# A change to a kernel

A Trainium2 kernel in raw Bass. Each change is traced through the code before it is run; then its result is given, and at the end why.

## The inputs

From the reference program:

~~~python
kernel_name = 'mk_adaln_d2_jaxref_r8_339e1a'
~~~

The reference program's inputs, by name, type and shape:

~~~text
L0_attn_x: float32 [2, 1024, 128]
L0_attn_W_in: float32 [512, 128]
L0_attn_conv_w: float32 [256, 4]
L0_attn_conv_b: float32 [256]
L0_attn_W_x: float32 [96, 256]
L0_attn_W_dt: float32 [256, 64]
L0_attn_b_dt: float32 [256]
L0_attn_A_log: float32 [256, 16]
L0_attn_D_param: float32 [256]
L0_attn_W_out: float32 [128, 256]
L0_ffn_router_w: float32 [8, 128]
L0_ffn_w1: float32 [8, 512, 128]
L0_ffn_b1: float32 [8, 512]
L0_ffn_w2: float32 [8, 128, 512]
L0_ffn_b2: float32 [8, 128]
L0_c: float32 [2, 128]
L0_wmod: float32 [128, 768]
L1_attn_rms_weight: float32 [128]
L1_attn_w_A: float32 [128, 128]
L1_attn_b_A: float32 [128]
L1_attn_w_x: float32 [128, 128]
L1_attn_w_sidegate: float32 [128, 128]
L1_attn_w_output: float32 [128, 128]
L1_attn_w_o: float32 [128, 128]
L1_ffn_router_w: float32 [16, 128]
L1_ffn_router_bias: float32 [16]
L1_ffn_bank_mag: float32 [16, 128, 256]
L1_ffn_bank_freq: float32 [16, 128, 256]
L1_ffn_bank_phase: float32 [16, 256]
L1_ffn_bank_down: float32 [16, 256, 128]
L1_ffn_norm_w: float32 [128]
L1_c: float32 [2, 128]
L1_wmod: float32 [128, 768]
~~~

## The kernel

This version passes the check below. Parts that the changes do not touch are left out, as marked.

~~~python
from contextlib import ExitStack
import concourse.bass as bass
from concourse import mybir
F32 = mybir.dt.float32
BF16 = mybir.dt.bfloat16
I32 = mybir.dt.int32
ALU = mybir.AluOpType
ACT = mybir.ActivationFunctionType
AX = mybir.AxisListType.X
P = 128
BATCH = 2
T = 2048
NTILE = T // P
CHUNK = 512
NCHUNK = T // CHUNK
CT = CHUNK // P
SEQ = T // BATCH
C = 128
DIN = 256
ND = DIN // P
NS = 16
TAPS = 4
PAD = TAPS - 1
R = 64
E0, F0 = 8, 512
E1, H1 = 16, 256
FK0, FK1 = F0 // P, H1 // P
ST0 = (2 * T + E0 * (P - 1)) // P
ST0 += -ST0 % 4
ST1 = (2 * T + E1 * (P - 1)) // P
ST1 += -ST1 % 4
# ... lines 32 to 34 left out
PICKS = 2 * NTILE
GT = 4
NG = ST1 // GT
LN_EPS = 1e-5
RMS_EPS1 = 1e-5
RMS_EPS2 = 1e-6
# ... lines 41 to 46 stand in the diff
TP, C_BANK, Y_BANK = 0, 0, 6
DECAY = (1, 2, 5)
FRONT, BACK = 3, 4
XT1, PA, PX, PS, PG, BK1, XT2, SQ1 = range(8)
SCORE = (SQ1, XT1)
W0, W1 = 3, 4
STEPS = NCHUNK * NS
PAIRS = STEPS // 2
RING = 4
TAB = 96
BRING, CRING = 3, 3
def columns(widths):
    at, out = 0, {}
    for name, w in widths:
        out[name] = slice(at, at + w)
        at += w
    return out, at
V, NVEC = columns([("conv", ND * TAPS), ("convb", ND), ("bdt", ND), ("alog", ND * NS), ("dskip", ND),
                   ("c", 2 * BATCH), ("rmsw", 1), ("ba", 1), ("rw0", E0), ("rw1", E1)])
K, NCONST = columns([("ident", P), ("tri", P), ("sel", NS), ("eiota", E1), ("jiota", ST1),
                     ("reset", E1 * NTILE)])
def adaln_two_layers(nc, x, consts, vecs, w_in, conv_rows, w_x, w_dt, w_out, w1, b1, w2, b2, wmod,
# ... lines 69 to 76 left out
    with ctx:
        start_at = 16512
        top = [start_at]
        def place(name, shape, dt=F32, at=None):
            size = 2 if dt == BF16 else 4
            for s in shape[1:]:
                size *= s
            begin = top[0] if at is None else at
            end = begin + (size + 31) // 32 * 32
            if at is None:
                top[0] = end
            assert end <= 229344, (name, end)
            return nc.alloc_sbuf_tensor_at(name, shape, dt, offset=begin), end
        def put(name, shape, dt=F32):
            return place(name, shape, dt)[0]
        def sem(name):
            return ctx.enter_context(nc.semaphore(name))
# ... lines 94 to 98 left out
        cst = put("cst", [P, NCONST])
        vec = put("vec", [P, NVEC])
        mod = put("mod", [P, 2, BATCH, 6, C])
        tri_b = put("tri_b", [P, P], BF16)
        ones_b = put("ones_b", [P, P], BF16)
        ones_f = put("ones_f", [P, E1])
        stats = put("stats", [P, CT, 6])
        ln_sum = put("ln_sum", [P, NCHUNK, CT])
        ln_dif = put("ln_dif", [P, NCHUNK, CT])
        ln_m2 = put("ln_m2", [P, NCHUNK, CT])
        ln_mean = put("ln_mean", [P, NCHUNK, CT])
        ln_rs = put("ln_rs", [P, NCHUNK, CT])
        NRT = 9
        route_at = top[0]
        route = put("route", [P, NRT, E1 * NTILE])
        mask_b = put("mask_b", [P, E1 * NTILE], BF16)
        m12 = put("m12", [P, 2, NTILE])
        low = put("low", [P, NTILE])
# ... lines 117 to 123 stand in the diff
        sc_wide = put("sc_wide", [P, 2 * BATCH, P])
        zero_s, e = place("zero_s", [P, C], at=sc_at)
        ones_c, e = place("ones_c", [P, P], at=e)
        diag_g, e = place("diag_g", [P, BATCH, P], at=e)
        modT = put("modT", [P, BATCH, 4])
        modT0 = put("modT0", [P, BATCH, 2])
        ln_mv = put("ln_mv", [P, NCHUNK, CT, 2])
        ln_nmr = put("ln_nmr", [P, NCHUNK, CT])
        eps_s = put("eps_s", [P, 4])
        neg_a = put("neg_a", [P, ND, NS])
        hR = put("hR", [P, CHUNK])
        nw_s = put("nw_s", [P, C])
        rb1_s = put("rb1_s", [P, E1])
        xcmp_at = top[0]
        xcmp = put("xcmp", [P, ST1 * E1])
# ... lines 139 to 180 left out
        yT, _ = place("yT", [P, ND, CHUNK], at=route_at + E1 * NTILE * 4)
        softp, e1 = place("softp", [P, ND, CHUNK], at=route_at + E1 * NTILE * 4)
        bc_f, e1 = place("bc_f", [2 * NS, 2, CHUNK], at=e1)
        assert e1 <= route_at + NRT * E1 * NTILE * 4
        dtlow, e1 = place("dtlow", [R, CHUNK], at=xcmp_at)
        assert e1 <= xcmp_at + ST1 * E1 * 4
        m_end = e
        mf_s, e = place("mf_s", [P, E1, 2 * H1], at=m_at)
        phase_s, e = place("phase_s", [P, E1, H1], at=e)
        w_end = e
        down_s, e = place("down_s", [P, E1, FK1, C], at=w_end - E1 * H1 * 4)
# ... lines 192 to 195 left out
        ht0, e = place("ht0", [P, 2, F0], at=e)
        ys0, e = place("ys0", [P, XR, C], at=e)
        y0_at = e
# ... lines 199 to 213 stand in the diff
        wo_s, e = place("wo_s", [P, C], at=e)
        wo_g, e = place("wo_g", [P, BATCH, C], at=e)
        mag, e = place("mag", [P, ST1, H1], at=w_end)
# ... lines 217 to 224 left out
        hold = route[:, 0:2 * GT, :].rearrange("p (q a) h -> p q a h", q=2)
        ps = ctx.enter_context(nc.psum_tensor("ps", [P, 8, CHUNK], F32))
        def bank(b, n=1):
            return ps[:, b, :] if n == 1 else ps[:, b:b + n, :]
        def chunk_of(buf, c):
            at = PAD + c % 2 * CHUNK
            return buf[:, c // 2, at:at + CHUNK]
        def decay_of(g, d):
# ... lines 233 to 245 stand in the diff
        conv_b, b_dt, d_skip = vec[:, V["convb"]], vec[:, V["bdt"]], vec[:, V["dskip"]]
        names = ("in_small in_x in_wmod in_ssm in_w1 in_l1 in_nw in_phase in_down zeros_set h_saved0 h_saved1 mod_silu mod_ps mod_done "
 "consts_b ln_stats ln_rstd h_ready hT_ps hT_sb conv_ps z_ps xc_ready zs_ready dbl_ps dtlow_sb "
 "dt_ps dt_taken softp_done dt_ready bcf_ready b_rows_saved z_raw xc_raw c_ps a_ready bu_ready scan_done prod_ready prod_pool "
 "sum_done y_ready o_ps x_added logit_ps logit_sb neg_ready pad_zeroed "
 "mask_ready rank_ps pick_exp pick_exp_done tiles_ready j_hot_ready p_hot_ready hi_ready lo_ready table_ps rows_ready "
# ... lines 252 to 254 left out
 "o_mix o_sq o_rstd o_final stored act_chain dve_chain pool_chain phase_done w_scaled").split()
        S = {n: sem(n) for n in names}
# ... lines 257 to 264 left out
        def _(sp):
            sp.dma_start(vec[:, :], vecs).then_inc(S["in_small"], 16)
            sp.dma_start(cst[:, :], consts).then_inc(S["in_small"], 16)
# ... lines 268 to 291 left out
            for c in range(NCHUNK):
# ... lines 293 to 295 left out
                for k in range(c * NS // 2, (c + 1) * NS // 2):
# ... lines 297 to 300 left out
                    if k >= CRING:
                        sp.wait_ge(S["prod_pool"], k - CRING + 1)
                    sp.dma_start(c_sb[:, k % CRING, :], b_rows[c, NS + n + 1, :].partition_broadcast(P)).then_inc(c_loaded[k % CRING], 16)
# ... lines 304 to 309 left out
            sp.wait_ge(S["x_added"], NCHUNK)
# ... lines 311 to 327 left out
            sp.wait_ge(S["up_sb1"], ST1 + GT)
# ... lines 329 to 336 left out
        def _(pool):
            chain = [0]
            def then(ins):
                chain[0] += 1
                ins.then_inc(S["pool_chain"], 1)
                pool.wait_ge(S["pool_chain"], chain[0])
            def take_rows(l, j, xl, ahead=XR):
                if j >= ahead:
                    pool.wait_ge(S[f"xt_ps{l}"], j - ahead + 3)
                pool.indirect_dma_start(xl[:, j % XR, :], None, h_dram[l],
                                        bass.IndirectOffsetOnAxis(ap=rows_i[:, 0, j:j + 1], axis=0)).then_inc(loaded[j % XR], 16)
            def put_rows(l, j, ys):
                pool.wait_ge(S[f"dn_sb{l}"], j + 3)
                pool.indirect_dma_start(y_dram[l], bass.IndirectOffsetOnAxis(ap=rows_i[:, 1, j:j + 1], axis=0),
                                        ys[:, j % XR, :], None).then_inc(saved[j % XR], 16)
            def weigh_tiles(l, st):
# ... lines 353 to 364 stand in the diff
            pool.memset(eps_s[:, 3:4], -0.5).then_inc(S["consts_b"], 1)
            pool.memset(eps_s[:, 2:3], (0.1 + PI / 2) / (2 * PI)).then_inc(S["consts_b"], 1)
            pool.wait_ge(S["mod_ps"], 2 * BATCH)
# ... lines 368 to 370 left out
            def inputs(g):
                c, n = divmod(g, NS)
# ... lines 373 to 381 left out
            def products(g):
# ... lines 383 to 387 left out
                nc.gpsimd.tensor_tensor(prod[:, g % RING, :, :], hs[:, g % RING, :, :],
                                        c_sb[:, k % CRING, :].unsqueeze(1).broadcast_to([P, ND, CHUNK]),
                                        ALU.mult).then_inc(S["prod_pool"], 1)
# ... lines 391 to 444 left out
        def _(act):
            chain = [0]
            def then(ins):
                chain[0] += 1
                ins.then_inc(S["act_chain"], 1)
                act.wait_ge(S["act_chain"], chain[0])
# ... lines 451 to 462 left out
            nc.scalar.activation(sc_wide[:, :, :], vec[:, V["c"]].unsqueeze(2).broadcast_to([P, 2 * BATCH, P]), ACT.Silu).then_inc(S["mod_silu"], 1)
# ... lines 464 to 467 left out
            def columns_first(c):
                act.wait_ge(S["hT_ps"], c + 1)
                act.wait_ge(S["pad_zeroed"], 1)
                nc.scalar.activation(chunk_of(hT, c), bank(TP), ACT.Copy).then_inc(S["hT_sb"], 1)
            def z_copy(c, d):
# ... lines 473 to 475 left out
                nc.scalar.activation(zsT[:, c % 2, d, :], bank(z_bank(c, d)), ACT.Copy).then_inc(S["z_raw"], 1)
# ... lines 477 to 489 left out
            def low_and_rows(c):
# ... lines 491 to 494 left out
                nc.scalar.activation(dtlow[:, :], ps[0:R, b, :], ACT.Copy).then_inc(S["dtlow_sb"], 1)
                nc.scalar.activation(bc_f[:, c % 2, :], ps[R:R + 2 * NS, b, :], ACT.Copy).then_inc(S["bcf_ready"], 1)
            def dt_parts(c, d):
# ... lines 498 to 504 left out
                nc.scalar.activation(softp[:, d, :], bank(b), ACT.Abs, bias=b_dt[:, d:d + 1]).then_inc(S["dt_taken"], 1)
            def dt_logs(c, d):
                act.wait_ge(S["dt_taken"], 2 * c + d + 1)
                then(nc.scalar.activation(softp[:, d, :], softp[:, d, :], ACT.Exp, scale=-1.0))
                nc.scalar.activation(bank(dt_bank(d)), softp[:, d, :], ACT.Ln, bias=1.0).then_inc(S["softp_done"], 1)
# ... lines 510 to 518 left out
            def carry_out(g):
                c, n = divmod(g, NS)
                act.wait_ge(S["scan_done"], 2 * g + 2)
                nc.scalar.activation(carry[:, :, n:n + 1], hs[:, g % RING, :, CHUNK - 1:CHUNK], ACT.Copy).then_inc(S["carried"], 1)
# ... lines 523 to 528 left out
            def columns_out(c):
# ... lines 530 to 533 left out
                nc.scalar.activation(hR[:, :], bank(BACK), ACT.Identity, bias=modT0[:, b, 1:2], scale=modT0[:, b, 0:1]).then_inc(S["hT_sb"], 1)
# ... lines 535 to 570 left out
                    after[n](c - 1)
            for n in sorted(after):
                after[n](NCHUNK - 1)
            act.wait_ge(S["pick_exp"], 1)
# ... lines 575 to 583 stand in the diff
            act.sem_inc(S["ht_sb0"], 2)
            def copy_xt(l, xt, j, u):
                act.wait_ge(S[f"xt_ps{l}"], j + 3)
                nc.scalar.activation(xt[:, u, :], ps[:, u, 0:P], ACT.Copy).then_inc(S[f"xt_sb{l}"], 1)
            def relu_ht(j, u):
                act.wait_ge(S["ht_ps0"], j + 3)
                nc.scalar.activation(ht0[:, u, :], bank(4 + u), ACT.Relu).then_inc(S["ht_sb0"], 1)
            copy_xt(0, xt0, 0, 0)
            copy_xt(0, xt0, 1, 1)
            with act.Fori(0, (ST0 - 4) // 4) as i:
# ... lines 594 to 596 left out
            for j in range(ST0 - 4, ST0):
# ... lines 598 to 602 left out
            nc.scalar.activation(mf_s[:, :, H1:2 * H1], mf_s[:, :, H1:2 * H1], ACT.Copy, scale=1.0 / (2 * PI)).then_inc(S["phase_done"], 1)
# ... lines 604 to 611 left out
            def columns_in(c):
# ... lines 613 to 615 left out
                nc.scalar.activation(chunk_of(hT, c), bank(XT1), ACT.Identity, bias=modT[:, b, 1:2], scale=modT[:, b, 0:1]).then_inc(S["hT1"], 1)
                if c:
                    act.wait_ge(S["ss_ps"], c)
                nc.scalar.activation(sq1[:, :], bank(XT1), ACT.Square, bias=modT[:, b, 1:2], scale=modT[:, b, 0:1]).then_inc(S["sq1"], 1)
# ... lines 620 to 623 left out
            def sigmoids(c):
                cs = slice(c * CHUNK, (c + 1) * CHUNK)
                act.wait_ge(S["p4_ps"], 4 * c + 2)
                nc.scalar.activation(sideT[:, cs], bank(PS), ACT.Sigmoid).then_inc(S["p4_side"], 1)
                act.wait_ge(S["p4_ps"], 4 * c + 3)
                nc.scalar.activation(aT[:, cs], bank(PA), ACT.Sigmoid, bias=vec[:, V["ba"]]).then_inc(S["p4_a"], 1)
                act.wait_ge(S["p4_ps"], 4 * c + 4)
                nc.scalar.activation(gateT[:, cs], bank(PG), ACT.Sigmoid).then_inc(S["p4_gate"], 1)
            def columns_router(c):
                b = c // 2
                act.wait_ge(S["t2_ps"], c + 1)
                nc.scalar.activation(chunk_of(hT, c), bank(XT2), ACT.Identity, bias=modT[:, b, 3:4], scale=modT[:, b, 2:3]).then_inc(S["hT2"], 1)
# ... lines 636 to 666 left out
            nc.scalar.activation(route[:, 8, 0:NTILE], route[:, 8, 0:NTILE], ACT.Exp).then_inc(S["pick_exp_done"], 1)
# ... lines 668 to 677 left out
            def group_abs(g, q, last=False, g1=None):
                act.wait_ge(S["theta1"], g + 1)
                for k in range(GT):
# ... lines 681 to 684 left out
                    nc.scalar.activation(fabs[:, q, k, :], ps[:, 2 + k, H1:2 * H1], ACT.Abs).then_inc(S["up_abs1"], 1)
# ... lines 686 to 725 left out
        def _(pe):
            def transposes(c):
# ... lines 728 to 730 left out
                for t in range(CT):
                    last = nc.tensor.transpose(ps[:, TP, t * P:(t + 1) * P], h_tok[:, c * CT + t, :], ident)
                last.then_inc(S["hT_ps"], 1)
            def score_first(c):
                pe.wait_ge(S["hT_sb"], NCHUNK + c + 1)
                for t in range(CT):
                    last = nc.tensor.matmul(ps[:, BACK, t * E1:t * E1 + E0], hR[:, t * P:(t + 1) * P],
                                            vec[:, V["rw0"]], start=True, stop=True)
                last.then_inc(S["logit_ps"], 1)
            def ranks(l, e):
                pe.wait_ge(S["mask_ready"], l + 1)
                n = e * NTILE
                nc.tensor.matmul(ps[:, 1, 0:n], tri_b[:, :], mask_b[:, 0:n], start=True, stop=True)
                nc.tensor.matmul(ps[:, 2, 0:n], ones_b[:, :], mask_b[:, 0:n], start=True, stop=True).then_inc(S["rank_ps"], 1)
            def table(l, st):
                for k in range(2):
# ... lines 747 to 754 stand in the diff
            pe.wait_ge(S["in_small"], 32)
            for lb, (q0, q1) in enumerate(((1, 2), (3, 4), (5, 6), (7, 0))):
                w = wmod_s[:, lb // BATCH, :]
                nc.tensor.matmul(bank(q0), sc_wide[:, lb, :], w[:, 0:CHUNK], start=True, stop=True)
                nc.tensor.matmul(ps[:, q1, 0:2 * C], sc_wide[:, lb, :], w[:, CHUNK:6 * C], start=True, stop=True).then_inc(S["mod_ps"], 1)
            pe.wait_ge(S["mod_done"], 1)
            def z_half(c, d):
# ... lines 762 to 766 left out
                nc.tensor.matmul(bank(z_bank(c, d)), win_s[:, DIN + d * P:DIN + (d + 1) * P], hT[:, b, lo:lo + CHUNK],
                                 start=True, stop=True).then_inc(S["z_ps"], 1)
            def conv(c, d):
# ... lines 770 to 774 left out
                for k in range(TAPS):
                    last = nc.tensor.matmul(bank(conv_bank(c, d)), wconv[:, k, d * P:(d + 1) * P], hT[:, b, lo + k:lo + k + CHUNK],
                                            start=k == 0, stop=k == TAPS - 1)
                last.then_inc(S["conv_ps"], 1)
            def low_rows(c):
                pe.wait_ge(S["xc_ready"], c + 1)
                for d in range(ND):
                    last = nc.tensor.matmul(ps[0:R + 2 * NS, dbl_bank(c), :], wx_s[:, d, :], xcT[:, c % 2, d, :], start=d == 0, stop=d == ND - 1)
                last.then_inc(S["dbl_ps"], 1)
            def dt_rows(c, d):
# ... lines 785 to 787 left out
                elif c >= 2:
                    pe.wait_ge(S["x_added"], c - 1)
                elif c == 1:
                    pe.wait_ge(S["z_raw"], 2)
                nc.tensor.matmul(bank(dt_bank(d)), wdt_s[:, d * P:(d + 1) * P], dtlow[:, :], start=True, stop=True).then_inc(S["dt_ps"], 1)
            def c_row(g):
                c, n = divmod(g, NS)
                if n == 0:
                    pe.wait_ge(S["bcf_ready"], c + 1)
                nc.tensor.matmul(bank(C_BANK), sel_f[:, n // 2, :], bc_f[:, c % 2, :], start=True, stop=True).then_inc(S["c_ps"], 1)
            def add_up(g):
                n = g % NS
                for d in range(ND):
                    last = nc.tensor.matmul(bank(Y_BANK + d), ident, prod[:, g % RING, d, :], start=n == 0, stop=n == NS - 1)
                last.then_inc(S["sum_done"], 1)
            def skip(c, d):
                nc.tensor.matmul(bank(Y_BANK + d), diag_d[:, d, :], xcT[:, c % 2, d, :], start=False, stop=False)
# ... lines 805 to 822 stand in the diff
            before = {0: lambda c: conv(c, 0), 1: lambda c: conv(c, 1), 3: low_rows, 4: lambda c: dt_rows(c, 0),
                      6: lambda c: z_half(c, 0), 7: lambda c: z_half(c, 1)}
            after = {2: project_out, 6: rows_back}
# ... lines 826 to 837 left out
            for b in range(BATCH):
                for i, k in enumerate((CB, SB)):
                    last = nc.tensor.matmul(ps[:, Y_BANK, b * 2 + i:b * 2 + i + 1], mod[:, 0, b, k, :], ident[:, 0:1], start=True, stop=True)
            last.then_inc(S["modT_ps"], 1)
            pe.wait_ge(S["hT_sb"], NCHUNK)
            c_row(0)
            for k in range(PAIRS):
                c, m = divmod(k, NS // 2)
                if m in before and c + 1 < NCHUNK:
                    before[m](c + 1)
                if m == 4 and c + 1 < NCHUNK:
# ... lines 849 to 861 stand in the diff
                    skip(c, m - 5)
                if m == NS // 2 - 1:
                    pe.wait_ge(S["prod_pool"], k + 1)
                    add_up(2 * k + 1)
                if m == NS // 2 - 1 and c:
# ... lines 867 to 870 left out
            ranks(0, E0)
            table(0, ST0)
            for b in range(BATCH):
                for i, k in enumerate((CA, SA, CB, SB)):
                    last = nc.tensor.matmul(ps[:, BACK, b * 4 + i:b * 4 + i + 1], mod[:, 1, b, k, :], ident[:, 0:1], start=True, stop=True)
            last.then_inc(S["modT_ps"], 1)
# ... lines 877 to 880 left out
            def turn_x(l, xl, j, j2, u):
                pe.wait_ge(loaded[u], j2 * 16 + 16 * (ROUND[l] + 1))
                nc.tensor.transpose(ps[:, u % 2, 0:P], xl[:, u, :], ident).then_inc(S[f"xt_ps{l}"], 1)
# ... lines 884 to 888 left out
            def turn_h0(j, u):
                pe.wait_ge(S["up_sb0"], j + 3)
                for k in range(FK0):
                    last = nc.tensor.transpose(ps[:, 4 + u, k * P:(k + 1) * P], hp0[:, u, k * P:(k + 1) * P], ident)
                last.then_inc(S["ht_ps0"], 1)
            def down_rows(l, j, u, n, fk, ht, w, e_n):
# ... lines 895 to 897 left out
                for k in range(fk):
                    last = nc.tensor.matmul(ps[:, 6 + u, 0:C], ht[:, u, k * P:(k + 1) * P],
                                            w[:, bass.ds(e, 1), k, :].rearrange("p a c -> p (a c)"), start=k == 0, stop=k == fk - 1)
                last.then_inc(S[f"dn_ps{l}"], 1)
# ... lines 902 to 904 left out
            pe.wait_ge(S["in_w1"], 16 * (2 * E0 + 2))
# ... lines 906 to 943 left out
            def rows_in(c):
# ... lines 945 to 947 left out
                for t in range(CT):
                    last = nc.tensor.transpose(ps[:, XT1, t * P:(t + 1) * P], h_tok[:, c * CT + t, :], ident)
                last.then_inc(S["t1_ps"], 1)
            def mean_square(c):
# ... lines 952 to 954 left out
                nc.tensor.matmul(bank(SQ1), ones_c[:, :], sq1[:, :], start=True, stop=True).then_inc(S["ss_ps"], 1)
            def project_in(c):
                pe.wait_ge(S["xn1"], c + 1)
                for m, b, free in ((1, PX, "b_gated"), (2, PS, "p4_side"), (0, PA, "p4_a"), (3, PG, "p4_gate")):
                    if c:
                        pe.wait_ge(S[free], c)
                    nc.tensor.matmul(bank(b), w4_s[:, m, :], xnT[:, c, :], start=True, stop=True).then_inc(S["p4_ps"], 1)
            def project_back(c):
# ... lines 963 to 966 left out
                for t in range(CT):
                    nc.tensor.matmul(ps[:, BK1, t * P:(t + 1) * P], gateT[:, c * CHUNK + t * P:c * CHUNK + (t + 1) * P],
                                     wo_g[:, c // 2, :], start=True, stop=False)
                    last = nc.tensor.matmul(ps[:, BK1, t * P:(t + 1) * P], h[:, t * P:(t + 1) * P], diag_g[:, c // 2, :],
                                            start=False, stop=True)
                last.then_inc(S["o1_ps"], 1)
            def rows_router(c):
# ... lines 974 to 976 left out
                for t in range(CT):
                    last = nc.tensor.transpose(ps[:, XT2, t * P:(t + 1) * P], h_tok[:, c * CT + t, :], ident)
                last.then_inc(S["t2_ps"], 1)
            def score_second(c):
                pe.wait_ge(S["hT2"], c + 1)
                pe.wait_ge(S["xn1"], NCHUNK)
                if c >= 2:
                    pe.wait_ge(S["logit_sb"], NCHUNK + c - 1)
                h = chunk_of(hT, c)
                for t in range(CT):
                    last = nc.tensor.matmul(ps[:, SCORE[c % 2], t * E1:(t + 1) * E1], h[:, t * P:(t + 1) * P], vec[:, V["rw1"]], start=True, stop=True)
                last.then_inc(S["logit_ps"], 1)
# ... lines 989 to 1033 left out
            def turn_h1(j, u):
                pe.wait_ge(S["hid1"], j + 1)
                for k in range(FK1):
                    last = nc.tensor.transpose(ps[:, 4 + u, k * P:(k + 1) * P], hd1[:, u, k * P:(k + 1) * P], ident)
                last.then_inc(S["ht_ps1"], 1)
# ... lines 1039 to 1053 left out
        def _(dve):
            chain = [0]
            def then(ins):
                chain[0] += 1
                ins.then_inc(S["dve_chain"], 1)
                dve.wait_ge(S["dve_chain"], chain[0])
# ... lines 1060 to 1098 left out
            def take_logits(l, c, e, b):
# ... lines 1100 to 1106 left out
                ins.then_inc(S["logit_sb"], 1)
                dve.wait_ge(S["logit_sb"], l * NCHUNK + c + 1)
            def best_two(e_n, ts):
                n, nt = e_n * NTILE, ts.stop - ts.start
                def et(r):
                    return route[:, r, 0:n].rearrange("p (e t) -> p e t", t=NTILE)[:, :, ts]
                def te(r):
                    return route[:, r, 0:n].rearrange("p (e t) -> p t e", t=NTILE)[:, ts, :]
                def over_e(a):
                    return a.unsqueeze(1).broadcast_to([P, e_n, nt])
                iota = cst[:, K["eiota"]][:, 0:e_n].unsqueeze(2).broadcast_to([P, e_n, nt])
                for k in range(2):
                    src, best = (0, 3)[k], m12[:, k, ts]
                    then(nc.vector.tensor_reduce(best, te(src), axis=AX, op=ALU.max))
                    then(nc.vector.tensor_tensor(et(4), et(src), over_e(best), ALU.is_equal))
                    then(nc.vector.tensor_scalar(et(4), et(4), -BIG, BIG, ALU.mult, ALU.add))
                    then(nc.vector.tensor_tensor(et(4), et(4), iota, ALU.add))
                    then(nc.vector.tensor_reduce(low[:, ts], te(4), axis=AX, op=ALU.min))
# ... lines 1125 to 1130 stand in the diff
                    return route[:, r, 0:n].rearrange("p (e t) -> p e t", t=NTILE)
                def te(r):
                    return route[:, r, 0:n].rearrange("p (e t) -> p t e", t=NTILE)
                def over_e(a):
                    return a.unsqueeze(1).broadcast_to([P, e_n, NTILE])
                nc.vector.tensor_tensor(mask_b[:, 0:n], route[:, 1, 0:n], route[:, 2, 0:n], ALU.add).then_inc(S["mask_ready"], 1)
                if l == 0:
# ... lines 1138 to 1178 stand in the diff
                dve.wait_ge(S["table_ps"], l + 1)
                then(nc.vector.tensor_copy(picked[:, 0:st], ps[:, 3, st:2 * st]))
                then(nc.vector.scalar_tensor_tensor(out=picked[:, 0:st], in0=ps[:, 3, 0:st], scalar=float(P), in1=picked[:, 0:st],
                                                    op0=ALU.mult, op1=ALU.add))
# ... lines 1183 to 1192 stand in the diff
                    then(nc.vector.tensor_reduce(ssum[:, :], te(8), axis=AX, op=ALU.add))
                    then(nc.vector.reciprocal(wts[:, 0, :], ssum[:, :]))
                    then(nc.vector.tensor_tensor(et(4), et(8), et(2), ALU.mult))
                    then(nc.vector.tensor_reduce(low[:, :], te(4), axis=AX, op=ALU.add))
# ... lines 1197 to 1202 left out
                else:
                    ex = route[:, 8, 0:NTILE]
                    then(nc.vector.tensor_scalar(low[:, :], ex, 1.0, None, ALU.add))
# ... lines 1206 to 1213 stand in the diff
            dve.wait_ge(S["neg_ready"], 1)
            nc.vector.tensor_scalar(neg_a[:, :, :], neg_a[:, :, :], -1.0, None, ALU.mult).then_inc(S["neg_ready"], 1)
            for c in range(NCHUNK):
                dve.wait_ge(S["in_x"], 16 * NCHUNK)
                norm_stats(c)
            for lb, (q0, q1) in enumerate(((1, 2), (3, 4), (5, 6), (7, 0))):
                dve.wait_ge(S["mod_ps"], lb + 1)
                m = mod[:, lb // BATCH, lb % BATCH, :, :].rearrange("p k c -> p (k c)")
                nc.vector.tensor_copy(m[:, 0:CHUNK], bank(q0))
                ins = nc.vector.tensor_copy(m[:, CHUNK:6 * C], ps[:, q1, 0:2 * C])
# ... lines 1224 to 1253 left out
            def scans(g):
                c, n = divmod(g, NS)
                dve.wait_ge(S["bu_ready"], g + 1)
                if g >= RING:
                    dve.wait_ge(S["carried"], carries(g - RING + 1))
                    if g % 2:
                        dve.wait_ge(S["prod_pool"], (g - RING) // 2 + 1)
# ... lines 1261 to 1269 left out
            def products(g):
# ... lines 1271 to 1274 left out
                nc.vector.tensor_tensor(prod[:, g % RING, :, :], hs[:, g % RING, :, :],
                                        bank(C_BANK).unsqueeze(1).broadcast_to([P, ND, CHUNK]),
                                        ALU.mult).then_inc(S["prod_ready"], 1)
            def gate_y(c):
                dve.wait_ge(S["sum_done"], (c + 1) * NS)
                dve.wait_ge(S["zs_ready"], c + 1)
                if c:
                    dve.wait_ge(S["o_ps"], c)
                nc.vector.tensor_tensor(yT[:, :, :], bank(Y_BANK, 2), zsT[:, c % 2, :, :], ALU.mult).then_inc(S["y_ready"], 1)
# ... lines 1284 to 1290 stand in the diff
            after = {2: gate_y, 6: add_x, 9: inverse_std, 15: router_rows}
# ... lines 1292 to 1297 stand in the diff
                if g % 2:
                    products(g - 1)
                if n == 1 and c >= 2:
                    take_logits(0, c - 2, E0, BACK)
                if n in before and c + 1 < NCHUNK:
# ... lines 1303 to 1314 stand in the diff
            ga = mod[:, 1, :, GA, :]
            then(nc.vector.tensor_tensor(wo_g[:, :, :], ga, wo_s[:, :].unsqueeze(1).broadcast_to([P, BATCH, C]), ALU.mult))
            then(nc.vector.tensor_tensor(diag_g[:, :, :], ga, ident.unsqueeze(1).broadcast_to([P, BATCH, P]), ALU.mult))
            dve.wait_ge(S["modT_ps"], 2)
            nc.vector.tensor_copy(modT[:, :, :], ps[:, BACK, 0:BATCH * 4].rearrange("p (b k) -> p b k", k=4)).then_inc(S["prep_done"], 1)
            dve.wait_ge(S["in_w1"], 16 * (2 * E0 + 2))
            dve.sem_inc(S["up_sb0"], 2)
            dve.sem_inc(S["dn_sb0"], 2)
            def at(j):
                return slice(j, j + 1) if isinstance(j, int) else bass.ds(j, 1)
            def expert_of(l, j, n):
                return dve.value_load(tile_i[TAB:TAB + 1, l, at(j)], min_val=0, max_val=n - 1)
            def bias_up(j, u):
                e = expert_of(0, j, E0)
# ... lines 1329 to 1365 left out
            def experts_in(c):
                y = y0[0][:, c * CT:(c + 1) * CT, :]
                xs = x_tok[:, c * CT:(c + 1) * CT, :]
# ... lines 1369 to 1375 left out
            def gated_scan(c):
                cs = slice(c * CHUNK, (c + 1) * CHUNK)
                dve.wait_ge(S["p4_side"], c + 1)
                nc.vector.tensor_tensor(bT[:, cs], bank(PX), sideT[:, cs], ALU.mult).then_inc(S["b_gated"], 1)
# ... lines 1380 to 1385 left out
            def attention_in(c):
                xs = x_tok[:, c * CT:(c + 1) * CT, :]
                dve.wait_ge(S["o1_ps"], c + 1)
                nc.vector.tensor_tensor(xs, xs, bank(BK1).rearrange("p (t c) -> p t c", c=C), ALU.add).then_inc(S["x1_added"], 1)
# ... lines 1390 to 1402 left out
            gated_scan(2)
            attention_in(1)
            gated_scan(3)
# ... lines 1406 to 1411 stand in the diff
            pick(1, E1, ST1)
            dve.wait_ge(S["phase_done"], 2)
            dve.sem_inc(S["up_sb1"], GT)
            def take_up(j, u):
                e = expert_of(1, j, E1)
                js = bass.ds(j, 1)
                dve.wait_ge(S["up_abs1"], j + 1)
                nc.vector.tensor_copy(mag[:, js, :].rearrange("p a h -> p (a h)"), ps[:, 2 + u, 0:H1])
                nc.vector.scalar_tensor_tensor(out=freq[:, js, :].rearrange("p a h -> p (a h)"), in0=ps[:, 2 + u, H1:2 * H1], scalar=0.0,
# ... lines 1421 to 1428 left out
            def turn(g, q):
                gs = bass.ds(g * GT, GT)
                dve.wait_ge(S["theta1"], g + 3)
                nc.vector.tensor_scalar(hold[:, q, :, :], freq[:, gs, :], MAGIC, None, ALU.add).then_inc(S["whole1"], 1)
                dve.wait_ge(S["whole1"], g + 1)
                nc.vector.scalar_tensor_tensor(out=freq[:, gs, :], in0=hold[:, q, :, :], scalar=-MAGIC, in1=freq[:, gs, :],
                                               op0=ALU.add, op1=ALU.subtract).then_inc(S["turned1"], 1)
# ... lines 1436 to 1456 left out
            def copy_ht(j, u):
                dve.wait_ge(S["ht_ps1"], j + 3)
                nc.vector.tensor_copy(ht1[:, u, :], ps[:, 4 + u, 0:H1]).then_inc(S["ht_sb1"], 1)
            def copy_y(j, g, k):
# ... lines 1461 to 1463 left out
                nc.vector.tensor_copy(ys1[:, k, :], ps[:, 6 + k % 2, 0:C]).then_inc(S["dn_sb1"], 1)
# ... lines 1465 to 1481 left out
            nc.vector.tensor_tensor(mod[:, 1, :, GB, :], mod[:, 1, :, GB, :], nw_s[:, :].unsqueeze(1).broadcast_to([P, BATCH, C]),
                                    ALU.mult).then_inc(S["dve_chain"], 1)
# ... lines 1484 to 1494 left out
            dve.wait_ge(S["dve_chain"], chain[0])
# ... lines 1496 to 1553 left out
~~~

## The check

Each version is built for the chip and then run in the instruction-level simulator with its race detector on. The run must end, and the outputs must be finite and agree with the reference within bounds. A version can fail by a data race, a semaphore race, a deadlock, NaN or inf, wrong values, a read of memory that it has not written, or a refusal by the build. The simulator fills memory that was never written with NaN and refuses most reads of bytes that still belong to an earlier tile.

## Change 1, to the kernel above

~~~diff
--- before.py
+++ after.py
@@ -41,6 +41,7 @@
 BIG = 64.0
 LOWEST = -3.0e38
 MAGIC = 1.5 * 2.0 ** 23
+MAGIC_P = P * MAGIC
 TURN = 6.283185
 PI = 3.141592653589793
 SA, CA, GA, SB, CB, GB = range(6)
@@ -117,7 +118,10 @@
         ssum = put("ssum", [P, NTILE])
         rows_i = put("rows_i", [P, 2, ST1], I32)
         wts = put("wts", [P, 2, NTILE])
-        tiles_e = put("tiles_e", [P, 4, E1])
+        tiles_e = put("tiles_e", [P, 2, E1 + 1])
+        minus_m = put("minus_m", [P, E1 + 1])
+        p_next = put("p_next", [P, 1])
+        spare = put("spare", [P, ST1])
         tile_f = put("tile_f", [P, ST1])
         tile_i = put("tile_i", [P, 2, ST1], I32)
         sc_at = top[0]
@@ -199,15 +203,16 @@
         y0 = [None, None]
         y0[0], e = place("y0a", [P, NTILE, C], at=e)
         y0[1], e = place("y0b", [P, NTILE, C], at=e)
-        p_hot, e = place("p_hot", [P, PICKS, P], BF16, at=y0_at)
-        j_rows, e = place("j_rows", [P, PICKS, 2 * ST1], BF16, at=e)
-        j_hot, e = place("j_hot", [P, PICKS, ST1], BF16, at=e)
+        p_hot, e = place("p_hot", [P, 2, P, NTILE], BF16, at=y0_at)
+        j_rows, e = place("j_rows", [P, 2, 2 * ST1, NTILE], BF16, at=e)
+        j_hot, e = place("j_hot", [P, 2, ST1, NTILE], BF16, at=e)
+        p_rep, e = place("p_rep", [P, P, NTILE], BF16, at=e)
+        j_rep, e = place("j_rep", [P, ST1, NTILE], BF16, at=e)
         slot_f, e = place("slot_f", [P, 2, NTILE], at=e)
-        tile_of, e = place("tile_of", [P, 2, NTILE], at=e)
-        row_of, e = place("row_of", [P, 2, NTILE], at=e)
+        slot_m, e = place("slot_m", [P, 2, NTILE], at=e)
+        tile_of, e = place("tile_of", [P, 2, NTILE], BF16, at=e)
+        row_of, e = place("row_of", [P, 2, NTILE], BF16, at=e)
         p_iota, e = place("p_iota", [P, P], at=e)
-        p_next, e = place("p_next", [P, 1], at=e)
-        spare, e = place("spare", [P, ST1], at=e)
         picked, e = place("picked", [P, ST1], at=e)
         rows_f, e = place("rows_f", [P, 2, ST1], at=e)
         w4_s, e = place("w4_s", [P, 4, C], at=e)
@@ -233,13 +238,15 @@
             return bank(DECAY[(2 * g + d) % 3])
         def summed(g):
             c, n = divmod(g, NS)
-            return c * NS + (1 if n == 0 else NS if n == NS - 1 else n if n % 2 == 0 else n + 2)
+            return c * NS + (1 if n == 0 else n + 1 if n >= NS - 3 else n if n % 2 == 0 else n + 2)
         def conv_bank(c, d):
             return FRONT if c else (FRONT, 5)[d]
         def dbl_bank(c):
             return FRONT if c else 7
         def dt_bank(d):
             return (FRONT, BACK)[d]
+        def out_bank(c):
+            return BACK if c + 1 < NCHUNK else FRONT
         def z_bank(c, d):
             return FRONT if c else (FRONT, BACK)[d]
         ident = cst[:, K["ident"]]
@@ -353,12 +360,14 @@
                 for k in range(2):
                     ks = slice(k * NTILE, (k + 1) * NTILE)
                     pool.wait_ge(S["j_hot_ready"], 2 * l + k + 1)
-                    nc.gpsimd.tensor_tensor(j_rows[:, ks, 0:st], j_hot[:, ks, 0:st],
-                                            cst[:, K["jiota"]][:, ks].unsqueeze(2).broadcast_to([P, NTILE, st]),
+                    nc.gpsimd.tensor_tensor(j_rows[:, k, 0:st, :], j_hot[:, k, 0:st, :],
+                                            cst[:, K["jiota"]][:, ks].unsqueeze(1).broadcast_to([P, st, NTILE]),
                                             ALU.mult).then_inc(S["hi_ready"], 1)
                 pool.wait_ge(S["rows_ready"], l + 1)
                 pool.wait_ge(S[f"h_saved{l}"], 16 * (NCHUNK + 1))
             pool.memset(ones_b[:, :], 1.0).then_inc(S["consts_b"], 1)
+            pool.memset(minus_m[:, :], -MAGIC_P)
+            pool.memset(tiles_e[:, :, 0:1], MAGIC_P)
             pool.memset(ones_f[:, :], 1.0).then_inc(S["consts_b"], 1)
             pool.memset(eps_s[:, 0:1], LN_EPS).then_inc(S["consts_b"], 1)
             pool.memset(eps_s[:, 1:2], RMS_EPS2).then_inc(S["consts_b"], 1)
@@ -575,9 +584,8 @@
             nc.scalar.activation(route[:, 8, 0:E0 * NTILE], route[:, 8, 0:E0 * NTILE], ACT.Exp).then_inc(S["pick_exp_done"], 1)
             def weigh_rows(l, st):
                 for k in range(2):
-                    ks = slice(k * NTILE, (k + 1) * NTILE)
                     act.wait_ge(S["j_hot_ready"], 2 * l + k + 1)
-                    nc.scalar.activation(j_rows[:, ks, st:2 * st], j_hot[:, ks, 0:st], ACT.Copy,
+                    nc.scalar.activation(j_rows[:, k, st:2 * st, :], j_hot[:, k, 0:st, :], ACT.Copy,
                                          scale=p_next[:, 0:1]).then_inc(S["lo_ready"], 1)
             weigh_rows(0, ST0)
             act.sem_inc(S["xt_sb0"], 2)
@@ -747,8 +755,9 @@
                     pe.wait_ge(S["hi_ready"], 2 * l + k + 1)
                     pe.wait_ge(S["lo_ready"], 2 * l + k + 1)
                     pe.wait_ge(S["p_hot_ready"], 2 * l + k + 1)
-                    for g in range(k * NTILE, (k + 1) * NTILE):
-                        last = nc.tensor.matmul(ps[:, 3, 0:2 * st], p_hot[:, g, :], j_rows[:, g, 0:2 * st], start=g == 0, stop=g == PICKS - 1)
+                    for t in range(NTILE):
+                        last = nc.tensor.matmul(ps[:, 3, 0:2 * st], p_hot[:, k, :, t], j_rows[:, k, 0:2 * st, t],
+                                                start=k + t == 0, stop=k == 1 and t == NTILE - 1)
                 last.then_inc(S["table_ps"], 1)
             pe.wait_ge(S["mod_silu"], 1)
             pe.wait_ge(S["in_wmod"], 16)
@@ -805,18 +814,20 @@
             def project_out(c):
                 if c + 1 < NCHUNK:
                     pe.wait_ge(S["dt_ready"], 2 * c + 4)
-                if c:
+                if c and c + 1 < NCHUNK:
                     pe.wait_ge(S["logit_sb"], c)
                 pe.wait_ge(S["y_ready"], c + 1)
                 for t in range(CT):
                     for d in range(ND):
-                        last = nc.tensor.matmul(ps[:, BACK, t * P:(t + 1) * P], yT[:, d, t * P:(t + 1) * P],
+                        last = nc.tensor.matmul(ps[:, out_bank(c), t * P:(t + 1) * P], yT[:, d, t * P:(t + 1) * P],
                                                 wout_g[:, c // 2, d, :], start=d == 0, stop=d == ND - 1)
                 last.then_inc(S["o_ps"], 1)
             def rows_back(c):
                 pe.wait_ge(S["xhat1"], c + 1)
                 if c + 2 < NCHUNK:
                     pe.wait_ge(S["dt_ready"], 2 * c + 6)
+                if c + 1 == NCHUNK:
+                    pe.wait_ge(S["logit_sb"], c)
                 for t in range(CT):
                     last = nc.tensor.transpose(ps[:, BACK, t * P:(t + 1) * P], h_tok[:, c * CT + t, :], ident)
                 last.then_inc(S["hT_ps"], 1)
@@ -849,13 +860,16 @@
                     dt_rows(c + 1, 1)
                 if m in after and c:
                     after[m](c - 1)
+                if m == NS // 2 - 1:
+                    pe.wait_ge(S["prod_pool"], k)
+                    add_up(2 * k - 1)
                 pe.wait_ge(S["prod_ready"], k + 1)
                 if k + 1 < PAIRS:
                     c_row(2 * k + 2)
                 if m == 0 and c:
                     pe.wait_ge(S["y_ready"], c)
                 add_up(2 * k)
-                if m:
+                if 0 < m < NS // 2 - 1:
                     pe.wait_ge(S["prod_pool"], k)
                     add_up(2 * k - 1)
                 if m in (5, 6):
@@ -1125,6 +1139,13 @@
                     then(nc.vector.tensor_tensor(et(1 + k), iota, over_e(low[:, ts]), ALU.is_equal))
                     if k == 0:
                         then(nc.vector.scalar_tensor_tensor(out=et(3), in0=et(1), scalar=LOWEST, in1=et(0), op0=ALU.mult, op1=ALU.add))
+            def scales(st):
+                j3 = cst[:, K["jiota"]]
+                p8 = p_iota[:, :].rearrange("p (a b) -> p a b", b=E1)
+                then(nc.vector.scalar_tensor_tensor(out=p8, in0=j3[:, 0:P // E1].unsqueeze(2).broadcast_to([P, P // E1, E1]), scalar=-float(E1),
+                                                    in1=cst[:, K["eiota"]].unsqueeze(1).broadcast_to([P, P // E1, E1]), op0=ALU.mult, op1=ALU.subtract))
+                then(nc.vector.tensor_copy(p_rep[:, :, :], p_iota[:, :].unsqueeze(2).broadcast_to([P, P, NTILE])))
+                then(nc.vector.tensor_scalar(j_rep[:, 0:st, :], j3[:, 0:st].unsqueeze(2).broadcast_to([P, st, NTILE]), float(P), None, ALU.mult))
             def pick(l, e_n, st):
                 n = e_n * NTILE
                 def et(r):
@@ -1138,41 +1159,31 @@
                     nc.vector.tensor_tensor(et(8), et(0), over_e(m12[:, 0, :]), ALU.subtract).then_inc(S["pick_exp"], 1)
                 else:
                     nc.vector.tensor_tensor(route[:, 8, 0:NTILE], m12[:, 1, :], m12[:, 0, :], ALU.subtract).then_inc(S["pick_exp"], 1)
-                p8 = p_iota[:, :].rearrange("p (a b) -> p a b", b=E1)
-                nc.vector.scalar_tensor_tensor(out=p8, in0=cst[:, K["jiota"]][:, 0:P // E1].unsqueeze(2).broadcast_to([P, P // E1, E1]), scalar=float(E1),
-                                               in1=cst[:, K["eiota"]].unsqueeze(1).broadcast_to([P, P // E1, E1]), op0=ALU.mult, op1=ALU.add)
-                then(nc.vector.tensor_reduce(p_next[:, :], cst[:, K["tri"]], axis=AX, op=ALU.add))
-                then(nc.vector.tensor_scalar(p_next[:, :], p_next[:, :], -1.0, float(P), ALU.mult, ALU.add))
-                then(nc.vector.tensor_scalar(spare[:, :], cst[:, K["jiota"]], float(P), float(2 * T), ALU.mult, ALU.add))
-                then(nc.vector.tensor_scalar(spare[:, :], spare[:, :], p_next[:, 0:1], None, ALU.add))
                 dve.wait_ge(S["rank_ps"], l + 1)
-                then(nc.vector.tensor_copy(route[:, 4, 0:n], ps[:, 2, 0:n]))
-                then(nc.vector.tensor_tensor_scan(route[:, 5, 0:n], cst[:, K["reset"]][:, 0:n], route[:, 4, 0:n], 0.0, ALU.mult, ALU.add))
+                then(nc.vector.tensor_tensor_scan(route[:, 5, 0:n], cst[:, K["reset"]][:, 0:n], ps[:, 2, 0:n], 0.0, ALU.mult, ALU.add))
                 tot = route[:, 5, 0:n].rearrange("p (e t) -> p e t", t=NTILE)[:, :, NTILE - 1]
-                then(nc.vector.tensor_scalar(tiles_e[:, 0, 0:e_n], tot, 1.0 / P, 0.5 - 0.5 / P, ALU.mult, ALU.add))
-                then(nc.vector.tensor_scalar(tiles_e[:, 1, 0:e_n], tiles_e[:, 0, 0:e_n], MAGIC, MAGIC, ALU.add, ALU.subtract))
-                then(nc.vector.tensor_tensor_scan(tiles_e[:, 2, 0:e_n], ones_f[:, 0:e_n], tiles_e[:, 1, 0:e_n], 0.0, ALU.mult, ALU.add))
-                then(nc.vector.tensor_tensor(tiles_e[:, 3, 0:e_n], tiles_e[:, 2, 0:e_n], tiles_e[:, 1, 0:e_n], ALU.subtract))
-                then(nc.vector.tensor_scalar(tiles_e[:, 3, 0:e_n], tiles_e[:, 3, 0:e_n], float(P), None, ALU.mult))
-                then(nc.vector.tensor_tensor(route[:, 5, 0:n], route[:, 5, 0:n], route[:, 4, 0:n], ALU.subtract))
-                then(nc.vector.tensor_tensor(route[:, 5, 0:n], route[:, 5, 0:n], ps[:, 1, 0:n], ALU.add))
-                then(nc.vector.tensor_tensor(et(5), et(5), tiles_e[:, 3, 0:e_n].unsqueeze(2).broadcast_to([P, e_n, NTILE]), ALU.add))
-                tiles = cst[:, K["jiota"]][:, 0:st].unsqueeze(1).broadcast_to([P, NTILE, st])
+                then(nc.vector.tensor_scalar(tiles_e[:, 0, 1:e_n + 1], tot, P / 2 - 0.5, MAGIC_P, ALU.add, ALU.add))
+                then(nc.vector.tensor_tensor_scan(tiles_e[:, 1, 0:e_n + 1], minus_m[:, 0:e_n + 1], tiles_e[:, 0, 0:e_n + 1], 0.0, ALU.add, ALU.add))
+                then(nc.vector.tensor_tensor(route[:, 5, 0:n], route[:, 5, 0:n], ps[:, 1, 0:n], ALU.subtract))
+                then(nc.vector.tensor_tensor(et(5), et(5), tiles_e[:, 1, 0:e_n].unsqueeze(2).broadcast_to([P, e_n, NTILE]), ALU.add))
+                two = route[:, 6:8, 0:n]
+                then(nc.vector.tensor_tensor(two, route[:, 1:3, 0:n], route[:, 5, 0:n].unsqueeze(1).broadcast_to([P, 2, n]), ALU.mult))
+                nc.vector.tensor_reduce(slot_f[:, 0, :], te(6), axis=AX, op=ALU.add)
+                then(nc.vector.tensor_reduce(slot_f[:, 1, :], te(7), axis=AX, op=ALU.add))
+                then(nc.vector.tensor_scalar(slot_m[:, :, :], slot_f[:, :, :], 0.5 - P / 2, MAGIC_P, ALU.add, ALU.add))
+                nc.vector.tensor_scalar(tile_of[:, :, :], slot_m[:, :, :], MAGIC_P, None, ALU.subtract)
+                then(nc.vector.scalar_tensor_tensor(out=row_of[:, :, :], in0=slot_m[:, :, :], scalar=-MAGIC_P, in1=slot_f[:, :, :],
+                                                    op0=ALU.add, op1=ALU.subtract))
                 for k in range(2):
-                    ks = slice(k * NTILE, (k + 1) * NTILE)
-                    then(nc.vector.tensor_tensor(route[:, 4, 0:n], route[:, 1 + k, 0:n], route[:, 5, 0:n], ALU.mult))
-                    then(nc.vector.tensor_reduce(slot_f[:, k, :], te(4), axis=AX, op=ALU.add))
-                    then(nc.vector.tensor_scalar(tile_of[:, k, :], slot_f[:, k, :], 1.0 / P, 0.5 / P - 0.5, ALU.mult, ALU.add))
-                    then(nc.vector.tensor_scalar(tile_of[:, k, :], tile_of[:, k, :], MAGIC, MAGIC, ALU.add, ALU.subtract))
-                    nc.vector.tensor_tensor(j_hot[:, ks, 0:st], tiles, tile_of[:, k, :].unsqueeze(2).broadcast_to([P, NTILE, st]),
+                    nc.vector.tensor_tensor(j_hot[:, k, 0:st, :], j_rep[:, 0:st, :], tile_of[:, k, :].unsqueeze(1).broadcast_to([P, st, NTILE]),
                                             ALU.is_equal).then_inc(S["j_hot_ready"], 1)
-                    then(nc.vector.scalar_tensor_tensor(out=row_of[:, k, :], in0=tile_of[:, k, :], scalar=-float(P), in1=slot_f[:, k, :],
-                                                        op0=ALU.mult, op1=ALU.add))
-                    nc.vector.tensor_tensor(p_hot[:, ks, :], p_iota[:, :].unsqueeze(1).broadcast_to([P, NTILE, P]),
-                                            row_of[:, k, :].unsqueeze(2).broadcast_to([P, NTILE, P]), ALU.is_equal).then_inc(S["p_hot_ready"], 1)
+                for k in range(2):
+                    nc.vector.tensor_tensor(p_hot[:, k, :, :], p_rep[:, :, :], row_of[:, k, :].unsqueeze(1).broadcast_to([P, P, NTILE]),
+                                            ALU.is_equal).then_inc(S["p_hot_ready"], 1)
                 cmp = xcmp[TAB:TAB + 1, 0:st * e_n].rearrange("p (j e) -> p j e", e=e_n)
-                then(nc.vector.tensor_tensor(cmp, cst[TAB:TAB + 1, K["jiota"]][:, 0:st].unsqueeze(2).broadcast_to([1, st, e_n]),
-                                             tiles_e[TAB:TAB + 1, 2, 0:e_n].unsqueeze(1).broadcast_to([1, st, e_n]), ALU.is_ge))
+                then(nc.vector.scalar_tensor_tensor(out=cmp, in0=cst[TAB:TAB + 1, K["jiota"]][:, 0:st].unsqueeze(2).broadcast_to([1, st, e_n]),
+                                                    scalar=float(P), in1=tiles_e[TAB:TAB + 1, 1, 1:e_n + 1].unsqueeze(1).broadcast_to([1, st, e_n]),
+                                                    op0=ALU.mult, op1=ALU.is_ge))
                 then(nc.vector.tensor_reduce(tile_f[TAB:TAB + 1, 0:st], cmp, axis=AX, op=ALU.add))
                 then(nc.vector.tensor_scalar(tile_f[TAB:TAB + 1, 0:st], tile_f[TAB:TAB + 1, 0:st], float(e_n - 1), None, ALU.min))
                 nc.vector.tensor_copy(tile_i[TAB:TAB + 1, l, 0:st], tile_f[TAB:TAB + 1, 0:st]).then_inc(S["tiles_ready"], 1)
@@ -1183,10 +1194,9 @@
                 nc.vector.tensor_scalar(rows_f[:, 0, 0:st], picked[:, 0:st], T + 0.5, -float(T), ALU.is_ge, ALU.mult)
                 then(nc.vector.scalar_tensor_tensor(out=rows_f[:, 1, 0:st], in0=picked[:, 0:st], scalar=0.0, in1=spare[:, 0:st],
                                                     op0=ALU.is_equal, op1=ALU.mult))
-                nc.vector.tensor_tensor(rows_f[:, 0, 0:st], rows_f[:, 0, 0:st], picked[:, 0:st], ALU.add)
-                then(nc.vector.scalar_tensor_tensor(out=rows_f[:, 1, 0:st], in0=picked[:, 0:st], scalar=-1.0, in1=rows_f[:, 1, 0:st],
-                                                    op0=ALU.add, op1=ALU.add))
-                nc.vector.tensor_copy(rows_i[:, :, 0:st], rows_f[:, :, 0:st]).then_inc(S["rows_ready"], 1)
+                nc.vector.tensor_tensor(rows_i[:, 0, 0:st], rows_f[:, 0, 0:st], picked[:, 0:st], ALU.add)
+                nc.vector.scalar_tensor_tensor(out=rows_i[:, 1, 0:st], in0=picked[:, 0:st], scalar=-1.0, in1=rows_f[:, 1, 0:st],
+                                               op0=ALU.add, op1=ALU.add).then_inc(S["rows_ready"], 1)
                 dve.wait_ge(S["tiles_ready"], l + 1)
                 dve.wait_ge(S["pick_exp_done"], l + 1)
                 if l == 0:
@@ -1206,8 +1216,7 @@
                     then(nc.vector.reciprocal(wts[:, 0, :], low[:, :]))
                     then(nc.vector.tensor_tensor(wts[:, 1, :], ex, wts[:, 0, :], ALU.mult))
             dve.wait_ge(S["in_small"], 32)
-            nc.vector.tensor_copy(tri_b[:, :], cst[:, K["tri"]]).then_inc(S["dve_chain"], 1)
-            chain[0] += 1
+            then(nc.vector.tensor_scalar(tri_b[:, :], cst[:, K["tri"]], -1.0, 1.0, ALU.mult, ALU.add))
             for d in range(ND):
                 nc.vector.tensor_scalar(diag_d[:, d, :], ident, d_skip[:, d:d + 1], None, ALU.mult)
             nc.vector.tensor_copy(sel_f[:, :, :], cst[0:2 * NS, K["sel"]][:, 0:NS:2].unsqueeze(2).broadcast_to([2 * NS, NS // 2, P]))
@@ -1284,7 +1293,7 @@
             def add_x(c):
                 dve.wait_ge(S["o_ps"], c + 1)
                 xs = x_tok[:, c * CT:(c + 1) * CT, :]
-                nc.vector.tensor_tensor(xs, xs, bank(BACK).rearrange("p (t c) -> p t c", c=C), ALU.add).then_inc(S["x_added"], 1)
+                nc.vector.tensor_tensor(xs, xs, bank(out_bank(c)).rearrange("p (t c) -> p t c", c=C), ALU.add).then_inc(S["x_added"], 1)
                 dve.wait_ge(S["x_added"], c + 1)
                 moments(c, "ln_stats")
             before = {11: lambda c: dt_and_u(c, 0), 12: lambda c: dt_and_u(c, 1)}
@@ -1292,6 +1301,10 @@
             norm_scale(3)
             dt_and_u(0, 0)
             dt_and_u(0, 1)
+            then(nc.vector.tensor_reduce(p_next[:, :], cst[:, K["tri"]], axis=AX, op=ALU.add))
+            then(nc.vector.tensor_scalar(p_next[:, :], p_next[:, :], -1.0, float(P), ALU.mult, ALU.add))
+            then(nc.vector.tensor_scalar(spare[:, :], cst[:, K["jiota"]], float(P), float(2 * T), ALU.mult, ALU.add))
+            then(nc.vector.tensor_scalar(spare[:, :], spare[:, :], p_next[:, 0:1], None, ALU.add))
             for g in range(STEPS):
                 c, n = divmod(g, NS)
                 scans(g)
@@ -1303,12 +1316,14 @@
                     before[n](c + 1)
                 if n in after and c:
                     after[n](c - 1)
+            gate_y(NCHUNK - 1)
             take_logits(0, NCHUNK - 2, E0, BACK)
-            gate_y(NCHUNK - 1)
+            scales(ST0)
             add_x(NCHUNK - 1)
             inverse_std(NCHUNK - 1)
+            best_two(E0, slice(0, NTILE - CT))
             take_logits(0, NCHUNK - 1, E0, BACK)
-            best_two(E0, slice(0, NTILE))
+            best_two(E0, slice(NTILE - CT, NTILE))
             pick(0, E0, ST0)
             dve.wait_ge(S["in_l1"], 32)
             then(nc.vector.tensor_scalar(w4_s[:, :, :], w4_s[:, :, :], vec[:, V["rmsw"]], None, ALU.mult))
@@ -1406,6 +1421,7 @@
             attention_in(2)
             attention_in(3)
             dve.wait_ge(S["in_nw"], 32)
+            scales(ST1)
             for c in range(NCHUNK):
                 take_logits(1, c, E1, SCORE[c % 2])
                 best_two(E1, slice(c * CT, (c + 1) * CT))
~~~

### Trace

1. Hunks in order.
- `MAGIC_P = P * MAGIC`. `tiles_e` becomes [P,2,17]; `minus_m`, `p_next` and `spare` become permanent.
- The `y0_at` overlay: `p_hot`, `j_rows`, `j_hot` with NTILE innermost; new `p_rep`, `j_rep`, `slot_m`; bf16 `tile_of`, `row_of`.
- `summed` remapped; `out_bank` added (BACK, or FRONT for chunk 3).
- Pool: new layout in `weigh_tiles`, two memsets. ACT: new layout in `weigh_rows`.
- PE: `table` strided, `project_out` and `rows_back` waits and bank, `add_up` order at m == 7.
- DVE: `scales`, a new `pick`, int32 written directly to `rows_i`, `tri_b` = 1 - tri, `add_x` bank, `p_next`/`spare` before the scans, a new tail order, `scales(ST1)`.

2. Constants. MAGIC_P = 1.5·2^30, where fp32 spacing is 128. `tot + 63.5 + MAGIC_P`: tot 0 gives 63.5, rounded to 0; tot 1 gives 64.5, to 128; tot 128 gives 191.5, to 128; tot 129 gives 192.5, to 256. That is ceil(tot/128)·128, with no tie for integer tot.

3. Tile scan. Step 0 is (-M + 0) + M = 0. Later steps are (-M + s) + (M + t) with s and t multiples of 128, all exact. So `tiles_e[:,1,e]` is the exclusive base and `[:,1,1:]` the inclusive one. `cmp` compares 128·j >= the inclusive base, equivalent to the old j >= tile count. Element 0 of row 0 comes from the Pool memset; the scan overwrites only row 1, so it is still valid for layer 1.

4. Are those memsets ordered before the DVE reads? They carry no increment, but `ones_f` with `consts_b` and every `prod_pool` increment come later on Pool. A Pool instruction completes only when all eight cores are done, and each core takes its instructions in turn. `scans` waits on `prod_pool` long before `pick`, so the values are in place.

5. Rank. Old: inclusive scan - tile total + triᵀ·mask. New: inclusive scan - (1-tri)ᵀ·mask, and (1-tri)ᵀ·mask = total - triᵀ·mask. Identical. The scan reads `ps[:, 2, 0:n]` as its only PSUM input, and the subtraction only `ps[:, 1]`; each keeps to one PSUM tensor input for VectorE, as the Trainium skill's PSUM page requires.

6. Slots. slot - 63.5 + M: slot 127 gives 63.5, to 0; slot 128 gives 64.5, to 128. `tile_of` is 128·tile, at most 128·47, exact in bf16. `row_of` is -(row), down to -127, exact. `p_iota` is -16a - b, matching `row_of`; -0 against +0 compares equal. `j_rep` is 128·j, matching `tile_of`. Picks k = 0 and 1 read masks `route[:,1:3]` and write rows 6 and 7, which lie inside NRT = 9.

7. Table. `p_hot[:, k, :, t]` is [128,128] and `j_rows[:, k, 0:2*st, t]` is [128, 80 or 96], both with a 32-byte step: SBUF operands stepping along the free axis, legal. Start occurs only at k+t == 0 and stop at k=1, t=15. hi uses jiota 0..15 and then 16..31, as before. Pool, ACT and DVE shapes are all [P, st, 16]. Semaphore counts 2l+k+1 hold, since both `j_hot` come before both `p_hot` and each keeps k order.

8. `rows_i[:,0]` has no increment, but the next DVE instruction raises `rows_ready`; the DVE queue is strict FIFO, so completion of the second follows the first. `rows_f` row 0 and row 1 are complete through `then` before either read. Values are integers, so int32 conversion is exact.

9. `add_up` order in one chunk: 0; 2,1; 4,3; ... 12,11; then 13,14,15. Counts: n=12 is 12, n=11 is 13, n=13 is 14, n=14 is 15, n=15 is 16. `summed` gives 12, 13, 14, 15, 16. Start at n=0 is first and stop at n=15 last.

10. Can the earlier `prod_pool >= k` at m=7 block? Product 2k-1 (n=13) uses the slot of n=9, whose sum has count 11, issued at m=5. Its C row does not come from `c_row`. Product n=14 needs n=10, count 10. `c_row(2k)` was issued at m=6. No cycle appears. Odd product n=15 needs n=11, count 13, from m=6.

11. Bank of chunk 3's projection. `project_out(3)` writes FRONT without a `logit_sb` wait. Who last used FRONT? The chunk-3 conv, dbl, dt and z results. It waits for `y_ready` 4; `gate_y(3)` follows `zs_ready` 4 and the DVE's own `dt_and_u(3, ·)`. The z conversion lines are partly omitted, but `zsT` cannot be ready before both halves are copied. `add_x(3)` reads `bank(out_bank(c))`, FRONT. `table(0)` later writes bank 3 only after `hi_ready`, which follows `add_x` through DVE order.

12. BACK at the tail. `score_first(2)` logits sit there; `rows_back(3)` now waits `logit_sb >= 3`, raised by `take_logits(0, 2)`. DVE issues `gate_y(3)`, then `take_logits(0,2)`, before `add_x`. `gate_y(3)` needs `sum_done` 64 and `o_ps` 3, neither depending on logits of chunk 2. No deadlock. `rows_back` also has its `xhat1` wait, satisfied as before.

13. Does early `best_two(E0, 0:12)` destroy `yT` (route rows 1..4)? `add_x(3)` waited `o_ps` 4, after PE's last `yT` read. `bc_f` rows were last read by earlier `c_row` calls on the same PE queue. Row 0 for t < 12 is filled by chunks 0 to 2. The slices 0:12 and 12:16 cover all tiles.

14. `scales(ST0)` writes before `project_out(3)` is known to be complete. `p_rep` begins at y0_at + 8192 + 6144 + 3072 = 17408 bytes, taking 4096; `j_rep` 1536; `p_iota` after. Which scan-phase buffer lies there? `gate_y(3)` waited for all sums, so products, the scan states behind them and C rows are consumed; `yT` is in `route`. `wout_g` and any late ACT read of `hs` are placed or ordered in omitted lines, so an overlap is not shown. This remains the main risk.

15. `scales(ST1)` follows `attention_in(3)`, hence `o1_ps` 4: `w4_s`, `wo_g` and `gateT` have been read. `p_rep` starts past both y0 buffers (16384 bytes). `mag` overlays later, after `pick(1)`.

16. Space. The overlay before `w4_s` grows from 19104 to 24512 bytes, 5408; permanent buffers grow about 224. The total cannot be formed from printed lines. `w4_s` also moves by that amount; its new neighbours in the scan phase are not printed.

17. `p_next` and `spare` are now written once, before the scans, each through `then`, in permanent bytes. ACT's `scale=p_next` read follows `j_hot_ready`, later on DVE.

18. Weighing: arithmetic, counts and bank changes close, and no certain fault is found. The riskiest new access is `scales(ST0)` into the overlay while PE still projects chunk 3; `gate_y`'s `sum_done` wait closes it for scan data, leaving only unseen placement. A race there would be the likeliest failure, with a space refusal next. The forecast is a pass.

Verdict before the run: it passes the check (chance of passing: 79 in 100).

### Result

The version passed the check.

## Why change 1 passed

A near version failed with a data race:

~~~text
RaceCondition: Single-core race (core 0)
WRITE(route_64) without proper synchronization with prior op READ(yT_127) which is PE instruction #306, but this WRITE is only synchronized with PE instructions through #300.
Prior Instruction I-2900 :  PE Matmult out=[dt.float32@ps_set+1792:[[4096, 128], [1, 128]]] in=[dt.float32@wout_g_111_set+384:[[512, 128], [1, 128]], dt.float32@yT_127_set+768:[[1024, 128], [1, 128]]] start_tensor_calc=False stop_tensor_calc=True tile_size=(128, 128) tile_position=(0, 0) 
[cut]
~~~

From that version to this one:

~~~diff
--- before.py
+++ after.py
@@ -1319,8 +1319,8 @@
             gate_y(NCHUNK - 1)
             take_logits(0, NCHUNK - 2, E0, BACK)
-            best_two(E0, slice(0, NTILE - CT))
+            scales(ST0)
             add_x(NCHUNK - 1)
             inverse_std(NCHUNK - 1)
-            scales(ST0)
+            best_two(E0, slice(0, NTILE - CT))
             take_logits(0, NCHUNK - 1, E0, BACK)
             best_two(E0, slice(NTILE - CT, NTILE))
~~~

`yT` is placed at `route_at + E1 * NTILE * 4`. It holds 2·512·4 = 4096 bytes, so it covers route rows 1 to 4 (1024 bytes each). `best_two` writes rows 4, 1, 3 and 2. PE still reads `yT` in `project_out(3)` after `gate_y(3)` has raised `y_ready`.

In the passing order `add_x(NCHUNK - 1)` comes first. Its `dve.wait_ge(S["o_ps"], c + 1)`, here 4, is met only by the last projection matmul, and `best_two(E0, slice(0, NTILE - CT))` follows it on the DVE. `scales(ST0)` takes the early place instead. It writes `p_iota`, `p_rep` and `j_rep`, none of them in `route`.

The near version ran the first `best_two` before that wait. Its message names a write of `route` against a PE read of `yT`. The read starts at `yT` element 768, which is d = 1, t = 2. The output at `ps+1792` is bank 3 (`FRONT`), column 256. Element 768 is also where route row 4 starts, so the write is likely `et(4)`. The DVE was synchronized with PE only through #300, and the read is #306.

The deciding rule comes from the code and the message: the bytes that a buffer shares with one it overlays may be written only after a wait that covers the last read of those bytes by another engine.

The trace in hindsight. Step 13 decided it: it placed `yT` on route rows 1 to 4 and closed the early `best_two` with `o_ps` 4. Steps 14 and 18 ranked `scales(ST0)` as the main risk, while the near version's fault was the one step 13 had closed. The pass settles, for the simulator, the doubts of steps 14 and 16: the early `scales` writes meet no live buffer, and the space suffices. Step 11 rested partly on left-out z conversion lines, and step 13 on the unprinted body of `take_logits` for row 0. Step 8 took completion order from the strict FIFO of the VectorE queue; the pass does not settle that for the chip.

To carry over. When a tail of work is moved earlier to fill a wait, list the byte range of every buffer it writes, overlays included, and check that a wait covering the last read of each overlaid buffer still comes before it.
